# A change to a kernel

A Trainium2 kernel in raw Bass. Each change is traced through the code before it is run; then its result is given, and at the end why.

## The inputs

The reference program's inputs, by name, type and shape:

~~~text
x: float32 [8, 512, 256]
ctx_1024: float32 [8, 1601, 256]
L0_attn_past_kv: float32 [16, 16, 16]
L0_attn_W_qkv: float32 [256, 768]
L0_attn_gn_weight: float32 [16]
L0_attn_gn_bias: float32 [16]
L0_xattn_Wq: float32 [256, 256]
L0_xattn_bq: float32 [256]
L0_xattn_Wk: float32 [256, 256]
L0_xattn_bk: float32 [256]
L0_xattn_Wv: float32 [256, 256]
L0_xattn_bv: float32 [256]
L0_xattn_Wo: float32 [256, 256]
L0_xattn_bo: float32 [256]
L0_ffn_gate_w: float32 [8, 256]
L0_ffn_lb_bias: float32 [8]
L0_ffn_expert_gate_w: float32 [8, 128, 256]
L0_ffn_expert_up_w: float32 [8, 128, 256]
L0_ffn_expert_down_w: float32 [8, 256, 128]
L0_ffn_shared_gate_w: float32 [256, 256]
L0_ffn_shared_up_w: float32 [256, 256]
L0_ffn_shared_down_w: float32 [256, 256]
~~~

## The kernel

This version passes the check below. Parts that the changes do not touch are left out, as marked.

~~~python
from contextlib import ExitStack
import numpy as np
import concourse.bass as bass
from concourse import mybir
F32 = mybir.dt.float32
BF16 = mybir.dt.bfloat16
F32R = mybir.dt.float32r
ALU = mybir.AluOpType
ACT = mybir.ActivationFunctionType
AX = mybir.AxisListType
P = 128
B, T, D, H = 8, 512, 256, 16
HD = D // H
TT = T // P
KT = D // P
HT = P // HD
NT = B * TT
S = 1601
SC = -(-S // P)
EPS = 1e-5
def widths(total, step):
    return [min(step, total - i) for i in range(0, total, step)]
# ... lines 23 to 30 stand in the diff
            return ctx.enter_context(nc.sbuf_tensor(name, shape, dt))
        def sem(name):
            return ctx.enter_context(nc.semaphore(name))
        ps = ctx.enter_context(nc.psum_tensor("r_ps", [P, 8, 512], F32))
        ident = sb("r_ident", [P, P])
# ... lines 36 to 42 stand in the diff
        wqkv = sb("r_wqkv", [P, KT, 3 * D])
        w_parts = [sb(f"r_w{part}", [P, KT, 3 * D], F32R) for part in ("_rounded", "_rest")]
        past = sb("r_past", [P, KT, HD])
        gw = sb("r_gw", [P, KT])
        gb = sb("r_gb", [P, KT])
        past_bd = sb("r_past_bd", [P, KT, P])
# ... lines 49 to 55 stand in the diff
        vz = sb("r_vz", [P, TT, H // 2, 4, HD])
# ... lines 57 to 63 stand in the diff
        rmv = sb("r_rmv", [P, 2])
        rs2 = sb("r_rs2", [P, 2])
        gs2 = sb("r_gs2", [P, 2])
# ... lines 67 to 69 left out
        std = sb("r_std", [P, TT])
        rstd = sb("r_rstd", [P, TT])
        ga = sb("r_ga", [P, KT])
# ... lines 73 to 79 stand in the diff
        stats_ready, stats_filled = sem("stats_ready"), sem("stats_filled")
        affine_ready, y_ready, y_filled = sem("affine_ready"), sem("y_ready"), sem("y_filled")
        x1_ready, vz_zero = sem("x1_ready"), sem("vz_zero")
        ident_loaded = sem("ident_loaded")
# ... lines 84 to 89 stand in the diff
            sp.dma_start(x_all[:, 0:TT, :], io["x"][0].rearrange("(n p) d -> p n d", p=P)).then_inc(x_loaded, 16)
            sp.dma_start(ident[:], io["ident"]).then_inc(ident_loaded, 16)
            sp.dma_start(wqkv[:], io["wqkv"].rearrange("(k p) n -> p k n", p=P)).then_inc(rw_loaded, 16)
            for t, name in ((kscale, "kscale"), (qdecay, "qdecay"), (headmask, "headmask"),
                            (blockmask, "blockmask"), (chunkdecay, "chunkdecay"), (meanw, "meanw"),
                            (decay, "decay"), (past, "past"), (gw, "gw"), (gb, "gb")):
# ... lines 96 to 102 left out
        def _(pe):
            def v_of(c, f):
                return vz[:, c, f * HT // 2:(f + 1) * HT // 2, 0:4:3, :]
            def turn_y(b):
                pe.wait_ge(y_ready, (b + 1) * KT)
# ... lines 108 to 115 left out
            def stats(b):
                pe.wait_ge(stats_ready, b + 1)
                pe.matmul(ps[:, R_BANKS, 0:2], meanw[:], rs2[:], start=True, stop=True).then_inc(stats_filled, 1)
            def turn_rows(b, bank):
                pe.wait_ge(xn_ready, b + 1)
                for f in range(KT):
                    o = bank()
                    for t in range(TT):
                        m = pe.transpose(ps[:, o, t * P:(t + 1) * P], xn[:, t, f * P:(f + 1) * P], ident[:])
                    m.then_inc(filled, 1)
            def product(out_, lhs, rhs):
                for n, (l, r) in enumerate(SPLIT_PASSES):
                    for kk in range(KT):
                        m = pe.matmul(out_, lhs(l, kk), rhs(r, kk), start=n == 0 and kk == 0,
                                      stop=n == len(SPLIT_PASSES) - 1 and kk == KT - 1)
# ... lines 131 to 144 stand in the diff
                    for f in range(KT):
                        product(ps[:, bank(), :],
                                lambda l, kk: w_parts[l][:, kk, part * D + f * P:part * D + (f + 1) * P],
                                lambda r, kk: xnT[r][:, kk, :]).then_inc(filled, 1)
                for c in range(TT):
                    o = bank()
# ... lines 151 to 176 stand in the diff
                    for f in range(KT):
                        pe.matmul(ps[:, o, f * P:(f + 1) * P], past_bd[:, f, :], qT[:, f, c * P:(c + 1) * P],
                                  start=f == 0, stop=False, skip_group_check=True)
                        if c:
                            pe.matmul(ps[:, o, f * P:(f + 1) * P], state[:, c, f, :], qg[:, f, c * P:(c + 1) * P],
                                      start=False, stop=False, skip_group_check=True)
                    for f in range(KT):
                        for odd in range(2):
                            for pair in range(HT // 2):
                                h = f * HT + 2 * pair + odd
                                m = pe.matmul(ps[32 * pair:32 * (pair + 1), o, f * P:(f + 1) * P],
                                              vz[:, c, h // 2, 2 * odd:2 * odd + 2, :].rearrange("p x d -> p (x d)"),
                                              probs[:, c % 2, h, :], start=False,
                                              stop=f == KT - 1 and odd == 1 and pair == HT // 2 - 1,
# ... lines 191 to 197 stand in the diff
                    if c == 1 and not (isinstance(b, int) and b == 0):
                        turn_y(b - 1)
                    states(c - 1)
                    output(c - 1)
# ... lines 202 to 208 stand in the diff
            pe.wait_ge(rw_split, 1)
            pe.wait_ge(consts, 16 * NCONST)
            pe.wait_ge(past_ready, 1)
            batch(0)
            with pe.Fori(1, B - 1) as b:
                batch(b)
            batch(B - 1, last=True)
            stats(B - 1)
            turn_y(B - 1)
        @block.scalar
        def _(act):
# ... lines 220 to 247 stand in the diff
        def _(pool):
            nc.gpsimd.memset(vz[:], 0.0).then_inc(vz_zero, 1)
            pool.wait_ge(rw_rounded, 1)
# ... lines 251 to 257 stand in the diff
                                        ALU.mult).then_inc(q_decayed, 1)
            def group_norm(b):
# ... lines 260 to 266 stand in the diff
                decay_q(b)
                group_norm(b - 1)
            group_norm(B - 1)
        @block.vector
        def _(dve):
            steps = [0]
            base = [0]
            def link(ins):
                steps[0] += 1
                ins.then_inc(link_r, 1)
                dve.wait_ge(link_r, base[0] + steps[0])
            def carry_wait():
                nc.vector.memset(carrier[:], 0.0)
            def row_moments(b):
                for t in range(TT):
                    ins = nc.vector.bn_stats(bst[:, t, :], x_all[:, bass.ds(b * TT + t, 1), :].rearrange("p o d -> p (o d)"))
# ... lines 283 to 287 left out
                nc.vector.tensor_scalar(var[:], lmv[:, :, 1], EPS, None, ALU.add).then_inc(var_ready, 1)
# ... lines 289 to 291 left out
            def normalise(b, n):
                dve.wait_ge(std_ready, n)
                link(nc.vector.reciprocal(rstd[:], std[:]))
                for t in range(TT):
                    ins = nc.vector.tensor_scalar(xn[:, t, :], x_all[:, bass.ds(b * TT + t, 1), :].rearrange("p o d -> p (o d)"),
                                                  lmv[:, t, 0:1], rstd[:, t:t + 1], ALU.subtract, ALU.mult)
                ins.then_inc(xn_ready, 1)
            def second_moments(b):
                for half in range(2):
                    dve.wait_ge(y_filled, b * 2 + (half + 1))
                    xb = x_all[:, bass.ds(b * TT + 2 * half, 2), :]
                    nc.vector.tensor_tensor(xb, xb, ps[:, Y_BANKS[half], :].rearrange("p (t d) -> p t d", t=2),
                                            ALU.add).then_inc(x1_ready, 1)
# ... lines 305 to 307 left out
            def keep_second(b, n):
                out = ln2[:, bass.ts(b, TT), :]
# ... lines 310 to 317 stand in the diff
                nc.vector.scalar_tensor_tensor(out=rs2[:, 1:2], in0=rmv[:, 0:1], scalar=rmv[:, 0:1],
                                               in1=rmv[:, 1:2], op0=ALU.mult, op1=ALU.add).then_inc(stats_ready, 1)
            def batch_variance(b):
                dve.wait_ge(stats_filled, b + 1)
                link(nc.vector.tensor_copy(gs2[:], ps[:, R_BANKS, 0:2]))
                link(nc.vector.tensor_scalar(rmv[:, 0:1], gs2[:, 0:1], gs2[:, 0:1], None, ALU.mult))
                link(nc.vector.tensor_scalar(rmv[:, 1:2], gs2[:, 1:2], rmv[:, 0:1], EPS, ALU.subtract, ALU.add))
                nc.vector.tensor_copy(var[:], rmv[:, 1:2].broadcast_to([P, TT])).then_inc(var_ready, 1)
            def batch_affine(n):
                dve.wait_ge(std_ready, n)
                link(nc.vector.reciprocal(rstd[:], std[:]))
# ... lines 329 to 383 stand in the diff
                    second_moments(b - 1)
                states(0)
                output(0)
                if not first:
                    keep_second(b - 1, roots + 2)
                scores(2)
                if not last:
# ... lines 391 to 393 left out
                if not last:
                    normalise(b + 1, roots + (1 if first else 3))
                scores(3)
                states(2)
# ... lines 398 to 411 stand in the diff
            for f in range(KT):
                ins = nc.vector.scalar_tensor_tensor(out=past_bd[:, f, :].rearrange("p (h e) -> p h e", h=HT),
                                                     in0=past_h[:, f], scalar=float(D), in1=mask_h[:, f],
                                                     op0=ALU.mult, op1=ALU.mult)
            ins.then_inc(past_ready, 1)
            dve.wait_ge(vz_zero, 1)
            batch(0, 1, first=True)
            base[0], steps[0] = steps[0], 0
            before = base[0]
            with dve.Fori(1, B - 1) as b:
                base[0] = (b - 1) * R_LINKS + before
                batch(b, 3 * b - 1)
# ... lines 424 to 430 stand in the diff
            keep_second(B - 1, 3 * B)
G = 4
GH = H // G
# ... lines 434 to 436 left out
XR = NB * HD
MR = 2
ROWS = 64
# ... lines 440 to 470 left out
        for c, item in zip(chunks, items):
# ... lines 472 to 487 left out
def work_of(prev, following):
    first = [[[] for _ in range(SC)] for _ in range(G)]
# ... lines 490 to 519 left out
def drains(items, by_act):
    return sum((item[0] in BY_ACT) == by_act for item in items)
PLANS = [work_of(b > 0, b < B - 1) for b in range(B)]
# ... lines 523 to 540 left out
        self.rows = (B - 1) * TT
class CrossInputs:
    def __init__(self, nc, ctx):
        def sb(name, shape):
            return ctx.enter_context(nc.sbuf_tensor(name, shape, F32))
        def sem(name):
            return ctx.enter_context(nc.semaphore(name))
# ... lines 548 to 561 left out
def cross_attention(nc, x_all, ln2, io, given, stats):
    with ExitStack() as ctx:
        def sb(name, shape, dt=F32):
            return ctx.enter_context(nc.sbuf_tensor(name, shape, dt))
        def sem(name):
            return ctx.enter_context(nc.semaphore(name))
        ps = ctx.enter_context(nc.psum_tensor("x_ps", [P, 8, 512], F32))
# ... lines 569 to 583 left out
        probs = sb("x_probs", [P, 2 * GH, T])
# ... lines 585 to 587 left out
        xn, xnT = o_all, oT
# ... lines 589 to 596 left out
        filled, drained_v, drained_a = sem("w_filled"), sem("w_drained_v"), sem("w_drained_a")
# ... lines 598 to 608 left out
        def split(engine, ops, dst, n, count, w):
            engine.wait_ge(drained_a, count)
            whole = rest[:, n % WHOLE, 0:w]
            ops.tensor_tensor(dst(0), whole, zero[:].broadcast_to([P, w]), ALU.add).then_inc(split_step, 1)
            engine.wait_ge(split_step, n + 1)
            ops.tensor_tensor(dst(1), whole, dst(0), ALU.subtract).then_inc(split_done, 1)
            engine.wait_ge(split_done, n + 1)
        def split_q(engine, ops, b, f, i, count):
            if b:
                engine.wait_ge(q_spilled, b * 16)
            c, w = Q_COLS[i]
            split(engine, ops, lambda j: qp[:, f, j, c:c + w], b * SPLITS + f * NQ + i, count, w)
        def split_k(engine, ops, b, f, i, count):
            c, w = K_COLS[i]
            if f:
                engine.wait_ge(k_spilled[0], b * 16 + 16)
            elif b:
                engine.wait_ge(k_spilled[1], b * 16)
            else:
                engine.wait_ge(ones_loaded, 16 * 2 * G)
# ... lines 629 to 631 left out
        def _(sp):
# ... lines 633 to 639 left out
            def load_group(b, g):
# ... lines 641 to 645 left out
                for dst, src, parts in ((qst[g], q_dram, QPARTS), (kst[g], k_dram, KPARTS)):
                    for half in range(2):
                        for n, part in enumerate(parts):
                            at = half * ROWS + n * HD
                            rows = src[b, f, part, lo:lo + GH * HD, :].rearrange("(j h d) c -> h d j c", h=2, d=HD)
                            sp.dma_start(dst[at:at + HD, :, :].bitcast(F32), rows[half]).then_inc(kq_loaded[g], 16)
            def attended(b, g):
                sp.wait_ge(s_filled, GH * (b * CHUNKS + (g + 1) * SC))
            def load_shift(g, count):
                sp.wait_ge(drained_a, count)
# ... lines 656 to 672 left out
            for b in range(B):
                following = b < B - 1
                if following:
                    sp.wait_ge(drained_a, done(b - 1, ("v", SC - 1)))
                    if b == 0:
                        sp.wait_ge(drained_a, done(LEADER, ("k", KT - 1, NK - 1)))
# ... lines 679 to 695 left out
        def _(pe):
            pe.wait_ge(consts, 16 * NCONST)
            def tail(o, g, pair, half, t):
                rows = slice(half * ROWS, half * ROWS + XR)
                return pe.matmul(o[:, t * TAIL:(t + 1) * TAIL], qst[g][rows, pair, t * P:(t + 1) * P],
                                 kst[g][rows, pair, TAIL_AT:S], start=True, stop=True)
            def fill(b, n, g=0):
                item = STREAM[n]
                kind = item[0]
                if n >= W_BANKS:
                    pe.wait_ge(drained_a if STREAM[n - W_BANKS][0] in BY_ACT else drained_v, NTH[n - W_BANKS])
# ... lines 707 to 711 left out
                elif kind == "q":
                    _, f, i = item
                    pe.wait_ge(drained_a, done(b, ("xnT", 1)))
# ... lines 715 to 718 left out
                elif kind == "k":
                    _, f, i = item
# ... lines 721 to 732 left out
                elif kind == "max":
                    _, mg, pair, half, t, i = item
                    if (pair, half, t, i) == (0, 0, 0, 0):
                        pe.wait_ge(kq_loaded[mg], KQ * (1 if b < 0 else b + 1 + (mg <= g)))
                    rows = slice(half * ROWS, half * ROWS + XR)
                    m = pe.matmul(o, qst[mg][rows, pair, t * P:(t + 1) * P], kst[mg][rows, pair, i * 512:(i + 1) * 512],
                                  start=True, stop=True)
                elif kind == "tails":
                    _, mg, pair, half = item
# ... lines 742 to 747 left out
                    m0.then_inc(filled, 1)
                elif kind == "shift":
                    pe.wait_ge(drained_v, done(b, ("tails", item[1], PAIRS - 1, 1)))
# ... lines 751 to 758 left out
                elif kind == "oT":
                    pe.wait_ge(drained_v, done(b, ("norm", G - 1)))
# ... lines 761 to 763 left out
                elif kind == "wo":
                    pe.wait_ge(drained_a, done(b, ("oT", 1)))
# ... lines 766 to 770 left out
                m.then_inc(filled, 1)
# ... lines 772 to 788 left out
            def scores(b, g, c, pair):
                w = min(P, S - c * P)
                for h in (1, 0):
# ... lines 792 to 794 left out
                    rows = slice(h * ROWS, h * ROWS + XR + MR)
                    pe.matmul(ps[0:w, n % S_BANKS, :], kst[g][rows, pair, c * P:c * P + w],
                              qst[g][rows, pair, :], start=True, stop=True).then_inc(s_filled, 1)
# ... lines 798 to 809 left out
            for b in range(B):
                for g in range(G):
                    pe.wait_ge(m_loaded, MLOADS * (b * G + g + 1))
                    for c in range(SC):
                        first, pieces, second = PLANS[b][g][c]
# ... lines 815 to 827 left out
        def _(act):
            def drain(b, n, g=0):
                item = STREAM[n]
                kind = item[0]
                o = ps[:, WORK + n % W_BANKS, :]
                if kind == "q":
                    _, f, i = item
                    keep_whole(o, bq[:, f:f + 1], (b + 1) * SPLITS + f * NQ + i, Q_COLS[i][1], n)
                elif kind == "k":
                    _, f, i = item
                    keep_whole(o, bk[:, f:f + 1], (b + 1) * SPLITS + KT * NQ + f * NK + i, K_COLS[i][1], n)
                elif kind == "v":
# ... lines 840 to 843 left out
                    act.wait_ge(filled, n + 1)
                    nc.scalar.activation(v_all[0:w, c, :], o[0:w, 0:D], ACT.Copy).then_inc(drained_a, 1)
                elif kind == "xnT":
                    if b > 0:
                        act.wait_ge(drained_v, done(b, ("wo", 1)))
                    act.wait_ge(filled, n + 1)
                    nc.scalar.activation(xnT[:, item[1], :], o, ACT.Copy).then_inc(drained_a, 1)
                elif kind == "oT":
                    act.wait_ge(filled, n + 1)
                    nc.scalar.activation(oT[:, item[1], :], o, ACT.Copy).then_inc(drained_a, 1)
                elif kind == "shift":
                    if b >= 0:
                        act.wait_ge(m_loaded, (b * G + g + 1) * MLOADS)
                    act.wait_ge(filled, n + 1)
                    nc.scalar.activation(mrows[:], o[0:GH * MR, :], ACT.Copy).then_inc(drained_a, 1)
            def keep_whole(o, bias, i, w, n):
                if i >= WHOLE:
                    act.wait_ge(split_done, i - WHOLE + 1)
                act.wait_ge(filled, n + 1)
                nc.scalar.activation(rest[:, i % WHOLE, 0:w], o[:, 0:w], ACT.Identity, bias=bias).then_inc(drained_a, 1)
            def evacuate(group):
                act.wait_ge(pv_used, group * SC)
                nc.scalar.activation(ou[:], ps[:, PV, :], ACT.Copy).then_inc(pv_evac, 1)
# ... lines 867 to 871 left out
            for b in range(B):
                for g in range(G):
                    for c in range(SC):
                        w = min(P, S - c * P)
                        for pair in range(2):
                            x = b * CHUNKS + g * SC + c
                            for s in range(GH * x + 2 * pair, GH * x + 2 * pair + 2):
# ... lines 879 to 881 left out
                                nc.scalar.activation(probs[0:w, s % (2 * GH), :], ps[0:w, s % S_BANKS, :],
                                                     ACT.Exp, scale=HD ** -0.5).then_inc(exp_done, 1)
                            if c == 1 and pair == 0 and (b or g):
                                if b and g == 0:
                                    act.wait_ge(drained_v, done(b - 1, ("norm", G - 2)))
                                elif b and g == 1:
                                    act.wait_ge(drained_v, done(b, ("norm", G - 1)))
                                elif g >= 2:
                                    act.wait_ge(drained_v, done(b, ("norm", g - 2)))
# ... lines 891 to 895 left out
            act.wait_ge(drained_v, done(B - 1, ("norm", G - 2)))
# ... lines 897 to 901 left out
        def _(pool):
# ... lines 903 to 906 left out
            def place_v(g):
                for rows, lo, hi in ((P, 0, SC - 1), (S - (SC - 1) * P, SC - 1, SC)):
                    cols = slice(g * GH * HD, (g + 1) * GH * HD)
                    nc.gpsimd.tensor_tensor(
                        vst[g][0:rows, lo:hi, :, 0:HD],
                        v_all[0:rows, lo:hi, cols].rearrange("p c (j d) -> p c j d", d=HD),
                        bv[0:rows, cols].rearrange("p (j d) -> p j d", d=HD).unsqueeze(1).broadcast_to(
                            [rows, hi - lo, GH, HD]), ALU.add).then_inc(v_ready, 1)
# ... lines 915 to 944 left out
        def _(dve):
            steps = [0]
            def link(ins):
                steps[0] += 1
                ins.then_inc(link_x, 1)
                dve.wait_ge(link_x, steps[0])
# ... lines 951 to 956 left out
            def drain(b, n, g=0):
                item = STREAM[n]
                kind = item[0]
                o = ps[:, WORK + n % W_BANKS, :]
                dve.wait_ge(filled, n + 1)
                if kind == "max":
                    _, _, pair, half, t, i = item
                    nc.vector.tensor_reduce(out=mx[:, 2 * pair + half, t, i:i + 1], in_=o, axis=AX.X,
                                            op=ALU.max).then_inc(drained_v, 1)
                elif kind == "tails":
                    _, _, pair, half = item
# ... lines 968 to 1033 left out
E = 8
TOPK = 2
# ... lines 1036 to 1039 left out
HG = NG // HALVES
HTILES = NT // HALVES
CHOICES = HTILES * TOPK
LOADED = 3
BATCHES = (CHOICES + E - 1) // LOADED
XTILES = LOADED * BATCHES
# ... lines 1046 to 1057 left out
def feed_forward(nc, x_all, stats, io, out, rows):
    with ExitStack() as ctx:
        def sb(name, shape, dt=F32):
            return ctx.enter_context(nc.sbuf_tensor(name, shape, dt))
        def sem(name):
            return ctx.enter_context(nc.semaphore(name))
        ps = ctx.enter_context(nc.psum_tensor("f_ps", [P, 8, 512], F32))
        GATE, UP, SMALL, DOWN, MISC = 0, 2, 3, 4, 6
# ... lines 1066 to 1085 left out
        xnT = sb("f_xnT", [P, KT, NT * P])
        logitsT = sb("f_logitsT", [P, T])
        logits = sb("f_logits", [P, NT, E])
        score = sb("f_score", [P, NT, E])
# ... lines 1090 to 1100 left out
        index = sb("f_index", [P, NT * TOPK], mybir.dt.uint32)
# ... lines 1102 to 1167 left out
        def _(sp):
# ... lines 1169 to 1184 left out
            def store(k):
                h, i = divmod(k, BATCHES)
                sp.wait_ge(y_kept, LOADED * (k + 1))
                dst = rows.y[h][i * LOADED * P:(i + 1) * LOADED * P, :]
# ... lines 1189 to 1197 left out
        def _(pe):
# ... lines 1199 to 1352 left out
        def _(act):
            def root(n):
                act.wait_ge(var_ready, n + 1)
                nc.scalar.activation(std[:, ROOTS[n]], mv[:, ROOTS[n], 1], ACT.Sqrt).then_inc(std_ready, 1)
            def scale_rows(n):
                act.wait_ge(shift_ready, 1)
                for t in range(n * TT, (n + 1) * TT):
                    nc.scalar.activation(xn[:, t, :], x_all[:, t, :], ACT.Identity, bias=shift[:, t:t + 1],
                                         scale=rstd[:, t:t + 1]).then_inc(xn_scaled, 1)
            def keep_logitsT(h):
                act.wait_ge(logitsT_filled, h + 1)
                at_least(act, logits_filled, h)
                nc.scalar.activation(logitsT[:], ps[:, GATE, :], ACT.Copy).then_inc(logitsT_kept, 1)
            def keep_turned(n):
                for f in range(KT):
                    act.wait_ge(turned, n * KT + f + 1)
                    nc.scalar.activation(xnT[:, f, n * T:(n + 1) * T], ps[:, turn_bank(n) + f, :],
                                         ACT.Copy).then_inc(xnT_kept, 1)
            def sigmoid(h):
                act.wait_ge(logits_drained, h + 1)
                half = slice(h * HTILES, (h + 1) * HTILES)
                nc.scalar.activation(score[:, half, :], logits[:, half, :], ACT.Sigmoid).then_inc(score_ready, 1)
# ... lines 1375 to 1378 left out
            def keep_xT(q):
                act.wait_ge(xT_filled, q + 1)
                at_least(act, gu_filled, q - 1)
                nc.scalar.activation(xT[:, q % 2, :], ps[:, MISC + q % 2, 0:D], ACT.Copy).then_inc(xT_kept, 1)
# ... lines 1383 to 1386 left out
            def keep_y(q):
# ... lines 1388 to 1391 left out
                nc.scalar.activation(yt[:, k % Y_SLOTS, i, :], ps[:, DOWN + q % 2, 0:D], ACT.Copy).then_inc(y_kept, 1)
# ... lines 1393 to 1419 left out
        def _(pool):
# ... lines 1421 to 1426 left out
            def get(i):
# ... lines 1428 to 1432 left out
                nc.gpsimd.indirect_dma_start(got[:, i % G_SLOTS, :], None, rows.y[h],
                                             bass.IndirectOffsetOnAxis(index[:, i:i + 1], 0)).then_inc(
# ... lines 1435 to 1445 left out
        def _(dve):
            steps = [0]
            def link(ins):
                steps[0] += 1
                ins.then_inc(link_f, 1)
                dve.wait_ge(link_f, steps[0])
# ... lines 1452 to 1458 left out
            def guard(n):
                nc.vector.tensor_scalar(mv[:, ROOTS[n], 1], mv[:, ROOTS[n], 1], EPS, None, ALU.add).then_inc(var_ready, 1)
# ... lines 1461 to 1463 left out
            def find_shift(n):
                nc.vector.scalar_tensor_tensor(out=shift[:, ROOTS[n]], in0=mv[:, ROOTS[n], 0], scalar=-1.0,
                                               in1=rstd[:, ROOTS[n]], op0=ALU.mult, op1=ALU.mult).then_inc(shift_ready, 1)
# ... lines 1467 to 1471 left out
            def keep_logits(h):
                dve.wait_ge(logits_filled, h + 1)
                filled = ps[:, GATE + 1, :].rearrange("p (t i e) -> p i t e", t=TT, i=HG)[:, :, :, 0:E]
# ... lines 1475 to 1478 left out
            def multiply(number):
# ... lines 1480 to 1482 left out
                nc.vector.tensor_tensor(hid[:, number % 2, :], ps[:, UP, :], act_g[:, number % 2, :],
                                        ALU.mult).then_inc(hid_done, 1)
            def add_down(n):
                for half in range(2):
# ... lines 1487 to 1492 left out
                    nc.vector.tensor_tensor(xb, xb, ps[:, DOWN + half, :].rearrange("p (t d) -> p t d", t=2),
                                            ALU.add).then_inc(down_drained, 1)
# ... lines 1495 to 1557 left out
            def keep_second(h):
# ... lines 1559 to 1565 left out
                nc.vector.tensor_scalar(expert_of[:, h, :], tile_e[:], E - 1.0, float(P), ALU.min,
                                        ALU.mult).then_inc(tiles_ready, 1)
            def keep_ids(h):
# ... lines 1569 to 1571 left out
                nc.vector.scalar_tensor_tensor(out=ids[:, h, :], in0=id_parts[:, 1, :], scalar=float(P),
                                               in1=id_parts[:, 0, :], op0=ALU.mult, op1=ALU.add).then_inc(ids_ready, 1)
            def weigh_shares():
# ... lines 1575 to 1580 left out
                nc.vector.tensor_reduce(out=sums[:, E:2 * E], in_=chosen[:].rearrange("p n e -> p e n"), axis=AX.X,
                                        op=ALU.add).then_inc(sums_ready, 1)
# ... lines 1583 to 1596 left out
            def expert_multiply(q):
                dve.wait_ge(e_silu, q + 1)
                at_least(dve, eT_filled, q - 1)
                nc.vector.tensor_tensor(e_hid[:, q % 2, :], ps[:, GATE + q % 2, P:2 * P], e_act[:, q % 2, :],
                                        ALU.mult).then_inc(e_done, 1)
# ... lines 1602 to 1606 left out
            def add_got():
# ... lines 1608 to 1612 left out
                nc.vector.scalar_tensor_tensor(out=x_all[:, t, :], in0=got[:, i % G_SLOTS, :], scalar=weight[:, t, k:k + 1],
                                               in1=x_all[:, t, :], op0=ALU.mult, op1=ALU.add).then_inc(added, 1)
# ... lines 1615 to 1674 left out
def build(nc, io, out, stage=3):
    with ExitStack() as ctx:
# ... lines 1677 to 1679 left out
        rows = Rows(nc)
# ... lines 1681 to 1687 left out
        else:
            with nc.semaphore("dbg") as dbg, nc.Block() as block:
                @block.sync
                def _(sp):
                    sp.dma_start(out.rearrange("b (n p) d -> p (b n) d", p=P), x_all[:]).then_inc(dbg, 16)
                    sp.wait_ge(dbg, 16)
def shape_constants():
    f = np.float32
    gamma = (f(1.0) - f(2.0) ** (f(-5.0) - np.arange(H, dtype=f))).astype(f)
    i = np.arange(P)
    head = i // HD
    diff = i[None, :] - i[:, None]
    decay = np.where(diff[:, None, :] >= 0, gamma[None, :, None] ** np.maximum(diff, 0)[:, None, :].astype(f), 0)
    hs = head[:, None] + HT * np.arange(KT)[None, :]
    qdecay = gamma[hs][:, :, None] ** i[None, None, :].astype(f)
    kscale = np.repeat(gamma[None, :] ** (P - i)[:, None].astype(f), HD, axis=1)
    return {
        "ident": np.eye(P, dtype=f),
# ... lines 1706 to 1712 stand in the diff
        "upper": (i[:, None] < i[None, :]).astype(f),
        "tile_at": np.tile(P * np.arange(HTILES, dtype=f), (P, 1)),
        "tile_no": np.tile(np.arange(XTILES, dtype=f), (P, 1)),
        "place_no": np.tile(np.arange(P, dtype=f), (P, 1)),
        "token_no": np.arange(P, dtype=f)[:, None],
        "token_tile": np.tile(np.repeat(np.arange(HTILES, dtype=f), TOPK), (P, 1)),
        "meanw": np.full((P, P), 1.0 / P, f),
    }
STAGE = 3
def kernel(**inputs):
    import concourse.bacc as bacc
    from concourse.bass_utils import run_bass_kernel_spmd as run
    a = {k: np.asarray(v) for k, v in inputs.items()}
    def rows(v):
        return np.broadcast_to(v[None, :], (P, v.shape[0]))
# ... lines 1728 to 1760 left out
~~~

## The check

Each version is built for the chip and then run in the instruction-level simulator with its race detector on. The run must end, and the outputs must be finite and agree with the reference within bounds. A version can fail by a data race, a semaphore race, a deadlock, NaN or inf, wrong values, a read of memory that it has not written, or a refusal by the build. The simulator fills memory that was never written with NaN and refuses most reads of bytes that still belong to an earlier tile.

## Change 1, to the kernel above

~~~diff
--- before.py
+++ after.py
@@ -23,8 +23,15 @@
 R_BANKS = 6
 SPLIT_PASSES = ((1, 0), (0, 1), (0, 0))
 Y_BANKS = (7, 6)
-R_ITEMS = 36
-R_LINKS = 19
+R_ITEMS = ("q", "q", "k", "k") + ("v",) * 4 + ("score",) * 8 + ("state", "state", "out") + 2 * (
+    ("score",) * 4 + ("state", "state", "out")) + ("xnT", "xnT", "out")
+R_LAST = R_ITEMS[:-3] + R_ITEMS[-1:]
+R_BY_ACT = ("q", "k", "out")
+R_LINKS = 17
+HPAIR = 2
+def r_drains(by_act, upto=None):
+    return sum((kind in R_BY_ACT) == by_act for kind in R_ITEMS[:upto])
+R_ACT, R_VEC = r_drains(True), r_drains(False)
 def retention(nc, x_all, ln2, io, cross_inputs):
     with ExitStack() as ctx:
         def sb(name, shape, dt=F32):
@@ -36,7 +43,7 @@
         decay = sb("r_decay", [P, H, P])
         qdecay = sb("r_qdecay", [P, KT, P])
         kscale = sb("r_kscale", [P, D])
-        headmask = sb("r_headmask", [P, HT])
+        headmask = sb("r_headmask", [P, HPAIR])
         blockmask = sb("r_blockmask", [P, P])
         chunkdecay = sb("r_chunkdecay", [P, KT])
         meanw = sb("r_meanw", [P, P])
@@ -49,7 +56,7 @@
         xn = sb("r_xn", [P, TT, D])
         xnT = [sb(f"r_xnT{part}", [P, KT, T], F32R) for part in ("_rounded", "_rest")]
         qT = sb("r_qT", [P, KT, T])
-        qwide = sb("r_qwide", [P, KT, HT, T])
+        qwide = sb("r_qwide", [P, KT, HPAIR, T])
         qg = sb("r_qg", [P, KT, T])
         kT = sb("r_kT", [P, KT, T])
         kd = sb("r_kd", [P, TT, D])
@@ -57,7 +64,7 @@
         probs = sb("r_probs", [P, 2, H, P])
         state = sb("r_state", [P, TT, KT, P])
         stmp = sb("r_stmp", [P, P])
-        rT = sb("r_rT", [P, KT, T])
+        rT = sb("r_rT", [P, TT, KT, P])
         bst = sb("r_bst", [P, TT, 6])
         lmv = sb("r_lmv", [P, TT, 2])
         rbst = sb("r_rbst", [P, TT, 6])
@@ -73,7 +80,8 @@
         gbm = sb("r_gbm", [P, KT])
         y = sb("r_y", [P, KT, T])
         x_loaded, consts = sem("x_loaded"), sem("r_consts")
-        filled, drained = sem("r_filled"), sem("r_drained")
+        filled, drained_v, drained_a = sem("r_filled"), sem("r_drained_v"), sem("r_drained_a")
+        rounded, chunk_stats = sem("r_rounded"), sem("r_chunk_stats")
         var_ready, std_ready = sem("var_ready"), sem("std_ready")
         xn_ready, past_ready = sem("xn_ready"), sem("past_ready")
         q_wide, q_decayed = sem("q_wide"), sem("q_decayed")
@@ -84,6 +92,15 @@
         rw_loaded, rw_rounded, rw_split = sem("rw_loaded"), sem("rw_rounded"), sem("rw_split")
         link_r = sem("r_link")
         NCONST = 10
+        def wait_drained(engine, b, upto):
+            by_act = R_ITEMS[upto - 1] in R_BY_ACT
+            n = r_drains(by_act, upto if upto > 0 else len(R_ITEMS) + upto)
+            if upto <= 0:
+                n -= R_ACT if by_act else R_VEC
+            if by_act:
+                engine.wait_ge(drained_a, b * R_ACT + n)
+            else:
+                engine.wait_ge(drained_v, b * R_VEC + (KT + n))
         block = ctx.enter_context(nc.Block())
         @block.sync
         def _(sp):
@@ -131,14 +148,13 @@
                 return m
             def batch(b, last=False):
                 k = [0]
-                start = KT + b * R_ITEMS
                 first = isinstance(b, int) and b == 0
                 def bank():
-                    if not (first and KT + k[0] < R_BANKS):
-                        pe.wait_ge(drained, start + (k[0] - R_BANKS + 1))
+                    if not (first and k[0] < R_BANKS):
+                        wait_drained(pe, b, k[0] - R_BANKS + 1)
                     k[0] += 1
                     return (KT + k[0] - 1) % R_BANKS
-                pe.wait_ge(drained, start if first else start - 1)
+                pe.wait_ge(drained_v, b * R_VEC + KT)
                 for part in range(2):
                     if part and not first:
                         stats(b - 1)
@@ -151,26 +167,28 @@
                     product(ps[:, o, D:2 * D], lambda l, kk: xnT[l][:, kk, c * P:(c + 1) * P],
                             lambda r, kk: w_parts[r][:, kk, 2 * D:3 * D])
                     if c == 0:
-                        pe.wait_ge(drained, start + 2 * KT)
+                        pe.wait_ge(drained_a, b * R_ACT + 2 * KT)
                     for f in range(KT):
                         m = pe.transpose(ps[:, o, f * P:(f + 1) * P], kT[:, f, c * P:(c + 1) * P], ident[:])
                     m.then_inc(filled, 1)
                 def scores(c):
+                    banks = [bank() for _ in range(TT)]
                     for f in range(KT):
                         if c == 0:
-                            pe.wait_ge(q_wide, b * KT * HT + (f + 1) * HT)
-                        for half in range(2):
-                            o = bank()
-                            pe.matmul(ps[:, o, :], kT[:, f, c * P:(c + 1) * P],
-                                      qwide[:, f, 4 * half:4 * half + 4, c * P:(c + 1) * P],
-                                      start=True, stop=True).then_inc(filled, 1)
+                            pe.wait_ge(q_wide, b * KT * HPAIR + (f + 1) * HPAIR)
+                        for i, o in enumerate(banks):
+                            rows = slice(32 * i, 32 * (i + 1))
+                            m = pe.matmul(ps[:, o, f * HPAIR * P:(f + 1) * HPAIR * P], kT[rows, f, c * P:(c + 1) * P],
+                                          qwide[rows, f, :, c * P:(c + 1) * P], start=True, stop=True)
+                            if f == KT - 1:
+                                m.then_inc(filled, 1)
                 def states(c):
                     for f in range(KT):
                         o = bank()
                         pe.matmul(ps[:, o, 0:P], kd[:, c, f * P:(f + 1) * P],
                                   v_of(c, f), start=True, stop=True).then_inc(filled, 1)
                 def output(c):
-                    pe.wait_ge(drained, start + probs_item[c])
+                    pe.wait_ge(drained_v, b * R_VEC + (KT + r_drains(False, probs_item[c])))
                     if c == 1:
                         pe.wait_ge(q_decayed, b + 1)
                     o = bank()
@@ -191,7 +209,7 @@
                                               tile_position=(0, 32 * pair), skip_group_check=True)
                     m.then_inc(filled, 1)
                 probs_item = [12, 18, 25, 32]
-                pe.wait_ge(drained, start + 8)
+                pe.wait_ge(drained_v, b * R_VEC + (KT + r_drains(False, 8)))
                 scores(0)
                 for c in range(1, TT):
                     scores(c)
@@ -202,7 +220,7 @@
                 if not last:
                     turn_rows(b + 1, bank)
                 output(TT - 1)
-                assert k[0] == R_ITEMS - last * KT
+                assert k[0] == len(R_LAST if last else R_ITEMS)
             order_of_banks = iter(range(KT))
             pe.wait_ge(ident_loaded, 16)
             turn_rows(0, lambda: next(order_of_banks))
@@ -220,28 +238,52 @@
             def root(n):
                 act.wait_ge(var_ready, n)
                 nc.scalar.activation(std[:], var[:], ACT.Sqrt).then_inc(std_ready, 1)
+            def read(b, k):
+                act.wait_ge(filled, b * len(R_ITEMS) + (KT + k + 1))
+                return ps[:, (KT + k) % R_BANKS, :]
+            def keep(b, k, dst):
+                nc.scalar.activation(dst, read(b, k), ACT.Copy).then_inc(drained_a, 1)
             def widen(b, f):
-                act.wait_ge(drained, KT + b * R_ITEMS + (f + 1))
-                for h in range(HT):
-                    ins = nc.scalar.activation(qwide[:, f, h, :], qT[:, f, :], ACT.Copy, scale=headmask[:, h:h + 1])
-                    ins.then_inc(q_wide, 1)
+                act.wait_ge(drained_a, b * R_ACT + (f + 1))
+                for x in range(HPAIR):
+                    nc.scalar.activation(qwide[:, f, x, :], qT[:, f, :], ACT.Copy,
+                                         scale=headmask[:, x:x + 1]).then_inc(q_wide, 1)
+            def round_rows(b, k):
+                for f in range(KT):
+                    nc.scalar.activation(xnT[0][:, f, :], read(b, k + f), ACT.Copy).then_inc(rounded, 1)
+            def keep_out(b, k, c):
+                nc.scalar.activation(rT[:, c].rearrange("p f t -> p (f t)"), read(b, k)[:, 0:D],
+                                     ACT.Copy).then_inc(drained_a, 1)
+            def batch(b, first=False, last=False):
+                outs = [k for k, kind in enumerate(R_LAST if last else R_ITEMS) if kind == "out"]
+                keep(b, 0, qT[:, 0, :])
+                widen(b, 0)
+                keep(b, 1, qT[:, 1, :])
+                keep(b, 2, kT[:, 0, :])
+                if not first:
+                    root(3 * b)
+                widen(b, 1)
+                keep(b, 3, kT[:, 1, :])
+                if not first:
+                    root(3 * b + 1)
+                    act.wait_ge(y_ready, b * KT)
+                keep_out(b, outs[0], 0)
+                if not last:
+                    root(2 if first else 3 * b + 2)
+                keep_out(b, outs[1], 1)
+                keep_out(b, outs[2], 2)
+                if not last:
+                    round_rows(b, R_ITEMS.index("xnT"))
+                keep_out(b, outs[3], 3)
+            root(1)
             act.wait_ge(rw_loaded, 16)
             nc.scalar.activation(w_parts[0][:], wqkv[:], ACT.Copy).then_inc(rw_rounded, 1)
-            root(1)
+            round_rows(0, -KT)
             act.wait_ge(consts, 16 * NCONST)
-            widen(0, 0)
-            widen(0, 1)
-            root(2)
+            batch(0, first=True)
             with act.Fori(1, B - 1) as b:
-                widen(b, 0)
-                root(3 * b)
-                widen(b, 1)
-                root(3 * b + 1)
-                root(3 * b + 2)
-            widen(B - 1, 0)
-            root(3 * B - 3)
-            widen(B - 1, 1)
-            root(3 * B - 2)
+                batch(b)
+            batch(B - 1, last=True)
             root(3 * B - 1)
             root(3 * B)
         @block.gpsimd
@@ -251,7 +293,7 @@
             nc.gpsimd.tensor_tensor(w_parts[1][:], wqkv[:], w_parts[0][:], ALU.subtract).then_inc(rw_split, 1)
             pool.wait_ge(consts, 16 * NCONST)
             def decay_q(b):
-                pool.wait_ge(drained, KT + b * R_ITEMS + KT)
+                pool.wait_ge(drained_a, b * R_ACT + KT)
                 qd = qdecay[:].unsqueeze(2).broadcast_to([P, KT, TT, P])
                 nc.gpsimd.tensor_tensor(qg[:].rearrange("p k (c t) -> p k c t", c=TT),
                                         qT[:].rearrange("p k (c t) -> p k c t", c=TT), qd,
@@ -260,7 +302,7 @@
                 pool.wait_ge(affine_ready, b + 1)
                 nc.gpsimd.tensor_tensor(pool_carrier[:], ga[:], gbm[:], ALU.add)
                 for f in range(KT):
-                    nc.gpsimd.tensor_scalar(y[:, f, :], rT[:, f, :], ga[:, f:f + 1], gbm[:, f:f + 1],
+                    nc.gpsimd.tensor_scalar(y[:, f, :].rearrange("p (c t) -> p c t", c=TT), rT[:, :, f, :], ga[:, f:f + 1], gbm[:, f:f + 1],
                                             ALU.mult, ALU.add).then_inc(y_ready, 1)
             decay_q(0)
             with pool.Fori(1, B) as b:
@@ -310,8 +352,8 @@
                 nc.vector.tensor_copy(out[:, :, 0], lmv[:, :, 0])
                 dve.wait_ge(std_ready, n)
                 link(nc.vector.reciprocal(out[:, :, 1], std[:]))
-            def batch_moments(items):
-                dve.wait_ge(drained, items)
+            def batch_moments(chunks):
+                dve.wait_ge(chunk_stats, chunks)
                 carry_wait()
                 link(nc.vector.bn_aggr(rmv[:], rbst[:]))
                 nc.vector.tensor_copy(rs2[:, 0:1], rmv[:, 0:1])
@@ -329,55 +371,52 @@
                 link(nc.vector.tensor_scalar(ga[:], gw[:], rstd[:, 0:1], None, ALU.mult))
                 link(nc.vector.tensor_scalar(gbm[:], ga[:], gs2[:, 0:1], None, ALU.mult))
                 nc.vector.tensor_tensor(gbm[:], gb[:], gbm[:], ALU.subtract).then_inc(affine_ready, 1)
-            def keep_xnT(f, o):
-                link(nc.vector.tensor_copy(xnT[0][:, f, :], ps[:, o, :]))
+            def keep_xnT(rows, f, o):
+                dve.wait_ge(rounded, rows * KT + (f + 1))
                 nc.vector.tensor_tensor(xnT[1][:, f, :], ps[:, o, :], xnT[0][:, f, :],
-                                        ALU.subtract).then_inc(drained, 1)
+                                        ALU.subtract).then_inc(drained_v, 1)
             def batch(b, roots, first=False, last=False):
                 k = [0]
-                start = KT + b * R_ITEMS
+                items = R_LAST if last else R_ITEMS
                 def item():
-                    dve.wait_ge(filled, start + (k[0] + 1))
+                    while items[k[0]] in R_BY_ACT:
+                        k[0] += 1
+                    dve.wait_ge(filled, b * len(R_ITEMS) + (KT + k[0] + 1))
                     k[0] += 1
                     return (KT + k[0] - 1) % R_BANKS
                 if not first:
-                    batch_moments(start)
-                for dst in (qT, kT):
-                    for f in range(KT):
-                        nc.vector.tensor_copy(dst[:, f, :], ps[:, item(), :]).then_inc(drained, 1)
-                    if dst is qT and not first:
-                        batch_variance(b - 1)
+                    batch_moments(b * TT)
+                    batch_variance(b - 1)
                 for c in range(TT):
                     o = item()
                     nc.vector.tensor_tensor(kd[:, c, :], ps[:, o, 0:D], kscale[:], ALU.mult)
                     nc.vector.tensor_copy(vz[:, c, :, 0:4:3, :], ps[:, o, D:2 * D].rearrange(
-                        "p (h x d) -> p h x d", x=2, d=HD)).then_inc(drained, 1)
+                        "p (h x d) -> p h x d", x=2, d=HD)).then_inc(drained_v, 1)
                     if c == 1 and not first:
                         batch_affine(roots + 1)
                 def scores(c):
-                    for f in range(KT):
-                        for half in range(2):
-                            h = f * HT + half * 4
-                            nc.vector.tensor_tensor(probs[:, c % 2, h:h + 4, :],
-                                                    ps[:, item(), :].rearrange("p (h t) -> p h t", h=4),
-                                                    decay[:, h:h + 4, :], ALU.mult).then_inc(drained, 1)
+                    def heads(of, i):
+                        return of.rearrange("p (f i x) t -> p i f (x t)", f=KT, x=HPAIR)[:, i]
+                    for i in range(TT):
+                        nc.vector.tensor_tensor(heads(probs[:, c % 2], i), ps[:, item(), :].rearrange("p (f t) -> p f t", f=KT),
+                                                heads(decay, i), ALU.mult).then_inc(drained_v, 1)
                 def states(c):
                     for f in range(KT):
                         o = item()
                         if c == 0:
                             nc.vector.tensor_tensor(state[:, 1, f, :], ps[:, o, 0:P], blockmask[:],
-                                                    ALU.mult).then_inc(drained, 1)
+                                                    ALU.mult).then_inc(drained_v, 1)
                         else:
                             link(nc.vector.tensor_tensor(stmp[:], ps[:, o, 0:P], blockmask[:], ALU.mult))
                             nc.vector.scalar_tensor_tensor(out=state[:, c + 1, f, :], in0=state[:, c, f, :],
                                                            scalar=chunkdecay[:, f:f + 1], in1=stmp[:],
-                                                           op0=ALU.mult, op1=ALU.add).then_inc(drained, 1)
-                            dve.wait_ge(drained, start + k[0])
+                                                           op0=ALU.mult, op1=ALU.add).then_inc(drained_v, 1)
+                            dve.wait_ge(drained_v, b * R_VEC + (KT + r_drains(False, k[0])))
                 def output(c):
-                    o = item()
-                    nc.vector.tensor_copy(rT[:, :, c * P:(c + 1) * P],
-                                          ps[:, o, 0:D].rearrange("p (f t) -> p f t", f=KT))
-                    nc.vector.bn_stats(rbst[:, c, :], ps[:, o, 0:D]).then_inc(drained, 1)
+                    assert items[k[0]] == "out"
+                    k[0] += 1
+                    dve.wait_ge(drained_a, b * R_ACT + r_drains(True, k[0]))
+                    nc.vector.bn_stats(rbst[:, c, :], rT[:, c].rearrange("p f t -> p (f t)")).then_inc(chunk_stats, 1)
                 scores(0)
                 scores(1)
                 if not first:
@@ -398,14 +437,14 @@
                 output(2)
                 if not last:
                     for f in range(KT):
-                        keep_xnT(f, item())
+                        keep_xnT(b + 1, f, item())
                 output(3)
-                assert k[0] == R_ITEMS - last * KT
+                assert k[0] == len(R_LAST if last else R_ITEMS)
             normalise_moments(0)
             normalise(0, 1)
             for f in range(KT):
                 dve.wait_ge(filled, f + 1)
-                keep_xnT(f, f)
+                keep_xnT(0, f, f)
             dve.wait_ge(consts, 16 * NCONST)
             past_h = past[:].unsqueeze(2).broadcast_to([P, KT, HT, HD])
             mask_h = blockmask[:].rearrange("p (h e) -> p h e", h=HT).unsqueeze(1).broadcast_to([P, KT, HT, HD])
@@ -424,7 +463,7 @@
             assert steps[0] == R_LINKS, steps[0]
             base[0], steps[0] = before + (B - 2) * R_LINKS, 0
             batch(B - 1, 3 * B - 4, last=True)
-            batch_moments(B * R_ITEMS)
+            batch_moments(B * TT)
             batch_variance(B - 1)
             batch_affine(3 * B - 1)
             second_moments(B - 1)
@@ -1706,7 +1745,7 @@
         "decay": decay.astype(f),
         "qdecay": qdecay.astype(f),
         "kscale": kscale.astype(f),
-        "headmask": (head[:, None] == np.arange(HT)[None, :]).astype(f),
+        "headmask": (head[:, None] % HPAIR == np.arange(HPAIR)[None, :]).astype(f),
         "blockmask": (head[:, None] == head[None, :]).astype(f),
         "chunkdecay": (gamma[hs] ** f(P)).astype(f),
         "ones": np.ones((P, P), f),
~~~

### Trace

1. Hunks in order.
- Constants: `R_ITEMS` becomes a 36-kind tuple, `R_LAST` 34; `R_BY_ACT`; `R_LINKS` 19→17; `HPAIR = 2`.
- Shapes: `headmask` [P,2], `qwide` [P,KT,2,T], `rT` [P,TT,KT,P].
- Semaphores: `drained` splits into `drained_v`, `drained_a`; new `rounded`, `chunk_stats`; helper `wait_drained`.
- PE: `bank()` waits; `scores` takes four banks with 32-row operands; waits renamed.
- ACT: now drains q, k, out banks, rounds `xnT[0]`, widens; `root` calls placed among them.
- Pool: `decay_q` waits on `drained_a`; `group_norm` reads the new `rT`.
- DVE: `batch_moments` on `chunk_stats`; `keep_xnT` on `rounded`; q/k copies removed; `scores` remapped; `output` reads `rT`.
- Constants table: `headmask` by head parity.

2. Counts. Items: 0-3 q,q,k,k; 4-7 v; 8-15 score; 16-17 state; 18 out; 19-22 score; 23-24; 25 out; 26-29; 30-31; 32 out; 33-34 xnT; 35 out. `R_ACT` = 4+4 = 8, `R_VEC` = 28. Two `link` calls leave with `keep_xnT`: 19−2 = 17, matching. `probs_item` 12, 18, 25, 32 gives DVE counts 8, 14, 20, 26 plus KT, the same items as before.

3. `bank()`, first batch. The prologue fills banks 0, 1. Items k=4, 5 reuse them, and `first and k[0] < R_BANKS` skips the wait. Is that open? `pe.wait_ge(drained_v, b * R_VEC + KT)` = 2 precedes, and those increments follow `dve.wait_ge(rounded, ...)`, so both ACT's and DVE's reads are over.

4. `wait_drained`, b=1. k=0: upto −5, item 31 (state), `r_drains(False, 31)` = 31−6 = 25, n = −3, wait 28+2−3 = 27 = KT+25. k=2: item 32 is checked by hand: upto −3 names item `R_ITEMS[-4]` = 32, out; `r_drains(True, 33)` = 7, n = −1, `drained_a` ≥ 7. k=5: upto 0, item 35, n = 8−8 = 0, wait 8. All correct. Each semaphore has one incrementing engine, and the Trainium skill, "PSUM — Partial Sum Buffer", gives ScalarE and VectorE strict FIFO queues.

5. Score matmuls. Operands start at partitions 0/32/64/96, each row tile i in its own bank within one `scores` call, so two row tiles of one call never share a bank; a later call takes a bank only after the wait in `bank()`. Both f write one bank with `start=True`; the second clears bits only and the data of f=0 stay. Only f=1 increments `filled`; the Trainium skill, "TensorE: Matmul & The Clock Gate", says matmuls complete in program order. No `tile_position` is passed for row 96 and no `skip_group_check`; how the builder treats that is not printed. Mapping: h = 8f+2i+x, rows 32i.. hold heads 2i, 2i+1, mask by parity. Values agree with `heads`.

6. Four banks up front: deadlock? `scores(1)` (k=12-15) needs items 6-9, all filled earlier. `scores(2)` (19-22) needs 13-16; `scores(3)` (26-29) needs 20-23. All are issued before. DVE's item 4 needs `stats(b-1)` through `batch_variance`, which PE issues after items 0-1. ACT `root(3b)` sits after item 2, which PE fills after `stats`. No cycle there. `act.wait_ge(y_ready, b*KT)` needs `batch_affine`, needing `root(3b+1)` issued just before it. `root(3b+2)` after out0 matches DVE's `normalise` position, though lines 391-393 are left out.

7. ACT and DVE on one bank. xnT banks: DVE reads after `rounded` ≥ (b+1)·2+f+1; ACT's reading of f=1 is on the next bank. Out banks are read by ACT alone now. No bank conflict.

8. ACT writes against earlier readers. `qT` of b: PE's fill of item 0 follows output(3) of b−1 and its `q_decayed` wait, so PE and Pool readers are done. `qwide`, `kT`, `xnT[0]` likewise through `filled`. `xnT[0]` versus DVE's previous subtract: PE waited `drained_v` at batch start. `rT[:, c]` versus Pool: `y_ready` ≥ 2b. Versus DVE `bn_stats` of b−1: `chunk_stats` → `stats_ready` → `affine_ready` → `y_ready`. Closed.

9. PE readers of ACT data. `kT`: `drained_a` ≥ 8b+4 at c=0. `qT` in output: covered by the same wait. `probs[:, 0]` rewritten by DVE `scores(2)` while PE output(0) reads it: DVE's `output(0)` waits `drained_a`, and item 19's fill follows item 18 anyway.

10. Removed waits. The old `batch_moments(start)` waited `drained` ≥ start, DVE's own semaphore, which ordered everything in b−1 before b. The new wait is `chunk_stats` ≥ 4b, on the last `bn_stats` of b−1, also the last DVE instruction of that batch. Equivalent. The final call gives 32 = 8·4 increments.

11. `batch_variance` now follows `batch_moments` directly. `rmv` is read by the `stats_ready` instruction and rewritten after `stats_filled`, which depends on it. Its last line writes `var`; the prior reader is ACT `root(3b−1)`, waited by `normalise` in b−1. `root(3b)` then reads. Roots: `roots` = 3b−1, `batch_affine(roots+1)` waits std 3b; `keep_second(roots+2)` waits 3b+1; `normalise(roots+3)` waits 3b+2.

12. That count corrects step 6. `batch_affine` needs `root(3b)`, not 3b+1. `root(3b+1)` waits `var_ready` ≥ 3b+1, which DVE raises for the second moments, in `second_moments(b−1)` (lines 305-307 are left out, but the second increment cannot precede `batch_affine`, since `var`/`std` are single buffers, and `keep_second` consumes it). `second_moments` needs `y_filled` from `turn_y(b−1)`, which PE issues after `scores(1)`. `scores(0)` needs `q_wide` from widen(b,1) and `kT` item 3, both issued before `root(3b+1)`. So PE reaches `turn_y` without out0, and ACT proceeds to out0 at item 18. `turn_y` needs `y_ready`, from Pool after `decay_q(b)` (`drained_a` ≥ 8b+2) and `affine_ready`. No cycle.

13. Bank 6. `R_BANKS` = 6 and `Y_BANKS[1]` = 6: `stats(b−1)` writes it after `stats_ready`; `second_moments(b−2)` read it earlier on DVE, before `chunk_stats`. Unchanged in effect.

14. `root(3b+2)` between out0 and out1. DVE `output(0)` needs out0, then `keep_second`, `scores(2)`, then the left-out lines raise `var_ready`. `scores(2)` fills need items ≤16 only. DVE `output(1)` needs out1, which sits behind `root(3b+2)`; whether the moments call precedes `output(1)` lies in lines 391-393. The order keep_second, scores(2), `if not last:` suggests the moments come first under that `if`, then states(1), output(1), which fills three lines exactly. PE item 31 needs out1; DVE by then has passed the moments call.

15. Prologue and state. ACT: `root(1)`, weights, `round_rows(0, -KT)` waits `filled` ≥ 1, 2 on banks 0, 1, dependent on `xn_ready` after `root(1)`. `state[:,1]` read by `states(1)` on DVE: the old code had no dedicated wait either side; the `link` calls in between wait on a later instruction. ACT writing F32R already occurs for `w_parts[0]`. `bn_stats` reads 256 contiguous SBUF columns written by `keep_out` after `drained_a`. `rbst` rewrite versus `bn_aggr`: linked. Last batch: `R_LAST` out at k=33, `r_drains(True, 34)` = 7, but that out is the 8th ACT increment: q,q,k,k,18,25,32,33. The wait is 56+7 = 63, already met by out2, so `bn_stats` of `rT[:, 3]` is not ordered after ACT's `keep_out(b, 33, 3)`. Nothing else closes it: the preceding DVE wait is `output(2)`, also 63.

16. Weighing. In batch 7, DVE `output(3)` reads `rT[:, 3]` with no order against ACT's write of the same bytes; it holds batch 6 data, so no unwritten read. This race exists on every schedule. A build refusal of the row-tiled matmuls would come earlier but rests on unknown builder behaviour. The forecast is a data race.

Verdict before the run: it fails with a data race (chance of passing: 5 in 100).

### Result

The version failed with a data race.

~~~text
RaceCondition: Single-core race (core 0)
WRITE(r_rT) without proper synchronization with prior op READ(r_rT) which is DVE instruction #631, but this WRITE is only synchronized with DVE instructions through #629.
Prior Instruction I-1700 : DVE BNStats wait:S[r_drained_a]>=63 out=[dt.float32@r_rbst_set+18:[[24, 128], [1, 6]]] in=[dt.float32@r_rT_set+768:[[1024, 128], [1, 256]]]  update:S[r_chunk_stats]++1
Current Instruction I-1042 : ACT Activation wait:S[r_filled]>=288 out=[dt.float32@r_rT_set+768:[[1024, 128], [1, 256]]] in=[dt.float32@r_ps_set+2560:[[4096, 128], [1, 256]], 0, 1, 0] func=ActivationFunctionType.Copy  update:S[r_drained_a]++1
~~~

## Trying a fix

Step 15 found it. In batch 7, `output(3)` counts `R_ITEMS[:34]`, 7 drains, while ACT follows `R_LAST`: 56 + 7 gives `r_drained_a`>=63. I-1700 (DVE, #631) reads `r_rT_set+768` too early; I-1042 (ACT, `r_filled`>=288) writes it, ordered only through #629. The wait must count `items`.

~~~diff
--- before.py
+++ after.py
@@ -416,5 +416,5 @@
                     assert items[k[0]] == "out"
                     k[0] += 1
-                    dve.wait_ge(drained_a, b * R_ACT + r_drains(True, k[0]))
+                    dve.wait_ge(drained_a, b * R_ACT + sum(kind in R_BY_ACT for kind in items[:k[0]]))
                     nc.vector.bn_stats(rbst[:, c, :], rT[:, c].rearrange("p f t -> p (f t)")).then_inc(chunk_stats, 1)
                 scores(0)
~~~

Counting `items[:34]` in batch 7 gives 8, so the wait becomes 64, which ACT's last `keep_out` supplies without needing `chunk_stats`; no cycle arises. Earlier batches keep their counts. Other prefix counts of the last batch's own items end before item 33, where the two tuples agree. The run had already reached batch 7, so the looped schedule was largely exercised. What remains is a fault in the final steps, the later stages or the values. Chance of passing: 90 in 100.

The patched version passed the check.

The passing run confirms that the lone count was the fault: with 64, the read of `rT[:, 3]` waits for the copy that fills it. The patch cures it with no surplus order, and gives up no part of the change; the patched version was not run on a chip. `wait_drained` and the wait in `states` still count in `R_ITEMS`. In the last batch they are right because every prefix of its own items that they count ends before item 33; where `upto` is 0 or less, `wait_drained` counts the batch before, which walks all of `R_ITEMS`.

## Why change 1 failed

The deciding rule comes from the code: `r_drains` always counts in `R_ITEMS`, but the last batch walks `R_LAST`, which lacks the two "xnT" items. Before the change DVE's `bn_stats` read the PSUM bank itself, after the `filled` wait in `item()`.

A chip could be harmed too (not run). The Trainium skill, "Trainium Architecture — The Big Picture", says engines synchronize only through semaphores, so batch 7's statistics could include stale rows.

The trace in hindsight. Step 15 decided it, with the right cause and count.

Steps 4 and 6 each hold a false statement. Step 4 says "upto −5, item 31": `R_ITEMS[-6]` is item 30; the wait of 27 stands. Step 6 says `batch_affine` needs "`root(3b+1)`": it waits `std_ready` ≥ `roots + 1` = 3b, as step 12 corrected.

Steps 12 and 14 rested on left-out lines, and step 14 guessed their order; the patched version keeps those lines and ends without deadlock. Step 5's doubt about the builder is settled: the row-tiled matmuls without `tile_position` were built. The trace named no second fault, and the run of the patched version showed none.

To carry over. When a first or last trip walks a shortened item list, recompute by hand every semaphore count derived from an item index for that trip. Check that the counting helper reads the list of the trip whose items it counts, or one that agrees with that list over the whole counted prefix.
